# A change to a kernel

A Trainium2 kernel in raw Bass. Each change is traced through the code before it is run; then its result is given, and at the end why.

## The inputs

From the reference program:

~~~python
kernel_name = 'mk_vit_tower_d1_tok_img256_r4_701a72'
~~~

The reference program's inputs, by name, type and shape:

~~~text
x: float32 [2, 1, 1024, 64]
L0_tok_d_gamma_batched: float32 [1024, 1024]
L0_tok_Wq: float32 [64, 64]
L0_tok_bq: float32 [64]
L0_tok_Wk: float32 [64, 64]
L0_tok_bk: float32 [64]
L0_tok_Wv: float32 [64, 64]
L0_tok_bv: float32 [64]
L0_tok_Wo: float32 [64, 64]
L0_tok_bo: float32 [64]
L0_tok_prelu_a: float32 []
L0_attn_E: float32 [64, 256]
L0_attn_Dx: float32 [256, 64]
L0_attn_Dy: float32 [256, 64]
L0_ffn_gate_w: float32 [64, 8]
L0_ffn_gate_b: float32 [8]
L0_ffn_w1: float32 [8, 64, 256]
L0_ffn_b1: float32 [8, 256]
L0_ffn_w2: float32 [8, 256, 64]
L0_ffn_b2: float32 [8, 64]
~~~

## The kernel

This version passes the check below. Parts that the changes do not touch are left out, as marked.

~~~python
import concourse.bass as bass
from concourse import mybir
from contextlib import ExitStack
B, T, D = 2, 1024, 64
N = 256
NE, F = 8, 256
P = 128
NT = T // P
HALF = T // 2
CAP = (5 * B * T) // (4 * NE)
SLOTS = NE * CAP
KS = CAP // 64
PAIRS = NE // 2
DECAY = 0.97
TILE_DECAY = DECAY ** P
WARM = 6
WARM_SCATTER = 50
LN_EPS, L1_EPS = 1e-5, 1e-12
BIG = 1e35
PROJ = [("wq", 2 * D), ("wk", 2 * D), ("wv", D), ("bq", 1), ("bk", 1), ("bv", D)]
PARAMS = [("wo", 2 * D), ("bo", D), ("dxt", N), ("dyt", N), ("et", 2 * D), ("a", 1), ("b1", 2 * NE), ("b2", PAIRS * D), ("gate", 2 * NE), ("gb", NE)]
CONSTS = [("ident", P), ("ident97", P), ("upper", P), ("tri", P), ("near", P), ("prev", P),
          ("grow", 1), ("decay", 1), ("first", NT * NE), ("base", NT * NE), ("halves", 2)]
def place(tau):
    return 2 * (tau % 4) + tau // 4
GROUPS = [(0, 0, 8), (1, 0, 4), (1, 4, 2), (1, 6, 2)]
RECURRENCE = ([("wo", 0, 9), ("prelu", 0, 20), ("centre", 0, 20), ("norm", 0, 30), ("norm", 1, 5), ("vt", 0, 16), ("vt", 1, 6)]
              + [("dx", n, 7) for n in range(4)]
              + [("usum", 0, 10), ("usum", 1, 10), ("clamp", 0, 22), ("beta", 0, 32), ("scan", 0, 13), ("at", 0, 26), ("scan", 1, 13),
                 ("at", 1, 24), ("wt", 0, 7), ("wt", 1, 7)]
              + [("chunk", j, 12) for j in range(NT)] + [("aT", 0, 20)] + [("dy", n, 9) for n in range(4)]
              + [("q", 0, 45), ("q", 1, 20), ("h2", 0, 22), ("h3", 0, 40), ("gate", 0, 30), ("slots", 0, 15)])
EXPERTS = ([("xt", 0, 130), ("up", 0, 25), ("xt", 1, 10), ("up", 1, 25)]
           + sum([[("down", p, 20), ("xt", p + 2, 10), ("up", p + 2, 25)] for p in range(PAIRS - 2)], [])
           + [("down", PAIRS - 2, 20), ("down", PAIRS - 1, 20), ("gather", 0, 0)])
MIXING_START = 10
MIXING_FILL = 14
def mixing_units(b):
    return ([("proj", b, i) for i in range(4)] + [("score", b, 0), ("score", b, 1), ("proj", b, 4)]
            + [("score", b, i) for i in range(2, 2 * NT)])
UNITS = {(b, name, i): n + b * (2 * NT + 5) for b in range(B) for n, (name, _, i) in enumerate(mixing_units(b))}
UNIT_LIST = sum([mixing_units(b) for b in range(B)], [])
def program_order():
    mixing = [[("x", b, 0), ("x", b, 1)] + mixing_units(b) + [("retained", b, 0)] for b in range(B)]
    at, timed = 0, []
    for name, i, share in RECURRENCE + EXPERTS:
        timed.append((at, (name, 0, i)))
        at += share
    at = MIXING_START
    for stage in mixing[1]:
        timed.append((at, stage))
        at += MIXING_FILL
    for name, i, share in RECURRENCE + EXPERTS:
        timed.append((at, (name, 1, i)))
        at += share
        if name == "slots":
            timed.append((at, ("prob", 0, 0)))
            timed.append((at, ("finish", 0, 0)))
    for n in range(1, len(GROUPS)):
        timed.append((at, ("finish", 1, n)))
    return mixing[0] + [stage for _, stage in sorted(timed, key=lambda entry: entry[0])]
ORDER = program_order()
def columns(table):
    at, out = 0, {}
    for name, width in table:
        out[name] = (at, at + width)
        at += width
    return out, at
ACOL, AWIDTH = columns(PROJ)
PCOL, PWIDTH = columns(PARAMS)
CCOL, CWIDTH = columns(CONSTS)
def build(nc, x2, wa, gammaT, params, consts, w1, w2, out, slots_in, slots_out):
    f32, f32r, bf16, i32 = mybir.dt.float32, mybir.dt.float32r, mybir.dt.bfloat16, mybir.dt.int32
    ALU = mybir.AluOpType
    ACT = mybir.ActivationFunctionType
    AX = mybir.AxisListType.X
    ctx = ExitStack()
    with ctx:
        def sb(name, shape, dt=f32):
            return ctx.enter_context(nc.sbuf_tensor(name, shape, dt))
        def pb(name, shape, dt=f32):
            return ctx.enter_context(nc.psum_tensor(name, shape, dt))
        def sem(name):
            return ctx.enter_context(nc.semaphore(name))
        def ts(j):
            return slice(j * P, (j + 1) * P)
        def hs(i):
            return slice(i * HALF, (i + 1) * HALF)
        def both(name, shape, dt=f32):
            return [sb(f"{name}_{b}", shape, dt) for b in range(B)]
        def small(name):
            return [sb(name, [P, NT, D]), small_room(name).rearrange("p (j d) -> p j d", d=D)]
        def flat(name):
            return [sb(name, [P, HALF]), small_room(name)]
        def small_room(name):
            k = small_used[0]
            small_used[0] += 1
            if k < NG:
                return gs[:, k, :]
            if k < NG + 4:
                return x_sb[(k - NG) // 2][:, hs(k % 2)]
            return sb(name + "_1", [P, HALF])[:, :]
        def in_gamma(name, shape, lo, pattern, **sizes):
            chunks = shape[1] * shape[2] // T
            view = gam[:, lo:lo + chunks, :] if pattern is None else gam[:, lo:lo + chunks, :].rearrange("p a t -> p (a t)").rearrange(pattern, **sizes)
            return [sb(name, shape), view]
# ... lines 107 to 113 left out
        par = sb("par", [P, PWIDTH])
        cst = sb("cst", [P, CWIDTH])
        warm = sb("warm", [P, HALF], bf16)
        w1_hilo = sb("w1_hilo", [P, NE, F], f32r)
# ... lines 118 to 129 left out
        hm = hm_all[:, :].rearrange("p (a g c t) -> p a g c t", a=2, g=2, c=2)
# ... lines 131 to 135 left out
        NG = 6
# ... lines 137 to 149 left out
        flat_ = "p a t -> p (a t)"
# ... lines 151 to 156 left out
        h3 = both("h3", [P, NT, D])
# ... lines 158 to 163 left out
        NC = 40
        col_sb = both("col_sb", [P, NC, NT])
        ring2 = pb("S01", [P, T])
        S2 = pb("S2", [P, HALF])
        S = [ring2[:, 0:HALF], ring2[:, HALF:T], S2[:, :]]
        R = pb("R", [P, HALF])
        M0 = [pb("M0", [P, HALF]), S2]
        M3 = [pb("M3", [P, HALF]), R]
        AB = [pb("AB", [P, T]), ring2]
        ABh = [[AB[b][:, 0:HALF], AB[b][:, HALF:T]] for b in range(B)]
        def pcol(name, lo=0, hi=P):
            a, z = PCOL[name]
            return par[lo:hi, a:z]
        def ccol(name):
            a, z = CCOL[name]
            return cst[:, a:z]
        DXB = [[M0[b][:, :], M3[b][:, :], ABh[b][0], ABh[b][1]] for b in range(B)]
        DYB = [[ABh[b][0], ABh[b][1], M0[b][:, :], ABh[b][0]] for b in range(B)]
        XTB = AB[0][:, 0:KS * P]
        UPB = [[M0[0]], [S2, ring2[:, 0:HALF], ring2[:, HALF:T], M0[0]]]
        DNB = [[M3[0][:, 0:CAP]], [R[:, 0:CAP], M3[0][:, 0:CAP]]]
        def over(col, n):
            return col.unsqueeze(2).to_broadcast([P, NT, n])
        d_x = [sem(f"d_x{b}") for b in range(B)]
        d_wa, d_par, d_cst, d_w1, d_w2 = (sem(n) for n in ("d_wa", "d_par", "d_cst", "d_w1", "d_w2"))
        d_gam = [sem(f"d_gam{i}") for i in range(NT)]
        d_zero, d_out = sem("d_zero"), sem("d_out")
        d_scatter = [sem(f"d_scatter{b}") for b in range(B)]
        d_xb = [[sem(f"d_xb{b}{p}") for p in range(PAIRS)] for b in range(B)]
        d_yb = [sem(f"d_yb{b}") for b in range(B)]
        d_gather = [sem(f"d_gather{g}") for g in range(len(GROUPS))]
        s_set = sem("s_set")
        s_bfc = sem("s_bfc")
        s_etc = sem("s_etc")
        s_whi, s_wlo = sem("s_whi"), sem("s_wlo")
# ... lines 199 to 220 left out
        s_h3t, s_h3tev = sem("s_h3t"), sem("s_h3tev")
        s_lg, s_lgev, s_dl, s_ex = sem("s_lg"), sem("s_lgev"), sem("s_dl"), sem("s_ex")
        s_oh, s_cum, s_cumev, s_slot = sem("s_oh"), sem("s_cum"), sem("s_cumev"), sem("s_slot")
        s_xt, s_xthi, s_xtlo = sem("s_xt"), sem("s_xthi"), sem("s_xtlo")
        s_up, s_hma, s_hmd = sem("s_up"), sem("s_hma"), sem("s_hmd")
# ... lines 226 to 229 left out
        SET_WARM, SET_ZERO, SET_BIG = 1, 3, 5
        block = ctx.enter_context(nc.Block())
        @block.sync
        def _(sp):
# ... lines 234 to 237 left out
            sp.dma_start(x_sb[1][:, :], x2[1]).then_inc(d_x[1], 16)
            sp.dma_start(par[:, :], params).then_inc(d_par, 16)
            sp.dma_start(cst[:, :], consts).then_inc(d_cst, 16)
            for g in range(2):
# ... lines 242 to 244 left out
            for b in range(B):
                rows = slots_in[b].rearrange("(p r) d -> p (r d)", p=P)
                for k in range(4):
                    sp.dma_start(rows[:, k * CAP:(k + 1) * CAP], yg[b][:, 0:KS, :].rearrange("p j d -> p (j d)")).then_inc(d_zero, 16)
            for b in range(B):
                sp.wait_ge(d_scatter[b], 16 * NT)
# ... lines 251 to 253 left out
                for p in range(PAIRS):
                    for g in range(2):
                        for twice in range(2):
                            sp.dma_start(xb[p][64 * g:64 * g + 64, :, twice, :], src[g, p]).then_inc(d_xb[b][p], 16)
                dst = slots_out[b].rearrange("(g e p k) d -> g e p (k d)", g=2, e=PAIRS, p=64)
                for p in range(PAIRS):
# ... lines 260 to 262 left out
            for n, (b, first, tiles) in enumerate(GROUPS):
                sp.wait_ge(s_fin, n + 1)
                for f in range(2):
                    lo, hi = f * HALF + first // 2 * P, f * HALF + (first + tiles) // 2 * P
                    sp.dma_start(out[b, lo:hi, :].rearrange("(j p) d -> p j d", p=P),
                                 fin[b][:, first + f:first + tiles:2, :]).then_inc(d_out, 16)
            sp.wait_ge(d_out, 16 * 2 * len(GROUPS))
        @block.gpsimd
        def _(pool):
            nc.gpsimd.memset(warm[:, :], 0.0).then_inc(s_set, 1)
            for b in range(B):
                nc.gpsimd.memset(yg[b][:, :, :], 0.0).then_inc(s_set, 1)
            nc.gpsimd.memset(ones[:, :], 1.0).then_inc(s_set, 1)
            nc.gpsimd.memset(big[:, :], BIG).then_inc(s_set, 1)
            def scaled_l(b, i):
                c = col_sb[b]
                pool.wait_ge(s_cl, b + 1)
                nc.gpsimd.tensor_tensor(lbc[b][:, :, :], hc[b][:, :, :], over(c[:, 21, :], D), ALU.mult).then_inc(s_lb, 1)
                nc.gpsimd.tensor_tensor(lb[b][:, :, :], hc[b][:, :, :], over(c[:, 20, :], D), ALU.mult).then_inc(s_lb, 1)
            def scatter(b, i):
                if b == 0:
                    pool.wait_ge(d_zero, 16 * 4 * B)
                pool.wait_ge(s_slot, b + 1)
                pool.wait_ge(s_h3, b + 1)
                for j in range(NT):
                    nc.gpsimd.indirect_dma_start(
                        slots_in[b], bass.IndirectOffsetOnAxis(ap=slot_i[b][:, j:j + 1], axis=0),
                        h3[b][:, j, :], None, bounds_check=SLOTS - 1, oob_is_err=False).then_inc(d_scatter[b], 16)
            def gather(b, i):
                pool.wait_ge(s_set, SET_ZERO)
                pool.wait_ge(d_zero, 16 * 4 * B)
                pool.wait_ge(d_yb[b], 16 * 2 * PAIRS)
                for n, (gb, first, tiles) in enumerate(GROUPS):
                    if gb != b:
                        continue
                    for j in range(first, first + tiles):
                        nc.gpsimd.indirect_dma_start(
                            yg[b][:, j, :], None, slots_out[b],
                            bass.IndirectOffsetOnAxis(ap=slot_i[b][:, j:j + 1], axis=0),
                            bounds_check=SLOTS - 1, oob_is_err=False).then_inc(d_gather[n], 16)
            def second_copy(b, i):
                if i == 0:
                    pool.wait_ge(s_r, b + 1)
                    nc.gpsimd.tensor_tensor(vn[b][:, :, 1, :], hc[b][:, :, :], over(col_sb[b][:, 4, :], D), ALU.mult).then_inc(s_vn2, 1)
# ... lines 307 to 311 left out
        def _(act):
            fn = nc.scalar.activation
            def split(b, i):
                if b == 0 and i == 0:
                    act.wait_ge(d_wa, 16)
                    fn(wa_hilo[:, :], wa_sb[:, 0:5 * D], ACT.Copy).then_inc(s_whi, 1)
                act.wait_ge(d_x[b], 16)
                if b > 0:
                    act.wait_ge(s_proj, 5 * b)
                fn(x_hi[:, hs(i)], x_sb[b][:, hs(i)], ACT.Copy).then_inc(s_xhi, 1)
            def proj(b, i):
                if i == 4:
                    return
                act.wait_ge(s_proj, 5 * b + i + 1)
                dst, bias = (q_hi, ACOL["bq"][0]) if i % 2 == 0 else (k_hilo, ACOL["bk"][0])
                fn(dst[:, hs(i // 2)], S[UNITS[b, "proj", i] % 3], ACT.Identity, bias=wa_sb[:, bias:bias + 1]).then_inc(s_hi, 1)
            def retained(b, i):
                act.wait_ge(s_gv, NT * (b + 1))
                fn(ret[b][:, :], R[:, :], ACT.Copy).then_inc(s_ret, 1)
                if b == 0:
                    act.wait_ge(d_par, 16)
                    fn(dx_hilo[:, :], pcol("dxt"), ACT.Copy).then_inc(s_whi, 1)
                else:
                    act.wait_ge(d_w1, 32)
                    fn(w1_hilo[:, :, :], w1_raw, ACT.Copy).then_inc(s_whi, 1)
            def half_root(b, k):
                c = col_sb[b]
                act.wait_ge(s_var[k], b + 1)
                fn(c[:, 30 + k, :], c[:, 25 + k, :], ACT.Sqrt, scale=0.25).then_inc(s_root[k], 1)
            def centre(b, i):
                act.wait_ge(s_hc, b + 1)
                fn(sq[b][:, :, :], hc[b][:, :, :], ACT.Square).then_inc(s_hsq, 1)
            def norm(b, k):
                half_root(b, k)
            def vt(b, i):
                act.wait_ge(s_vt, 2 * b + i + 1)
                fn(vh[b][:, hs(i)], ABh[b][i], ACT.Copy).then_inc(s_vhi, 1)
            def dx(b, n):
                act.wait_ge(s_dx, 4 * b + n + 1)
                fn(w[b][:, n % 2, hs(n // 2)], DXB[b][n], ACT.Relu).then_inc(s_u, 1)
            def turned(b, g):
                act.wait_ge(s_wt, 4 * b + g + 1)
                tiles = 2 if g < 3 else 1
                fn(wT[b][:, 2 * g:2 * g + tiles, :].rearrange("p j n -> p (j n)"),
                   ABh[b][g % 2][:, 0:tiles * 2 * P], ACT.Copy).then_inc(s_wtev, 1)
            def chunk(b, j):
                if j in (1, 3):
                    turned(b, j // 2 + 2)
            def aT_(b, i):
                act.wait_ge(s_a, b + 1)
                fn(aT2[b][:, :], M0[b][:, :], ACT.Square).then_inc(s_aev, 1)
                fn(aT[b][:, :], M0[b][:, :], ACT.Copy).then_inc(s_aev, 1)
                half_root(b, 2)
            def q(b, i):
                if i == 0:
                    act.wait_ge(s_q, b + 1)
                    fn(sq[b][:, :, :].rearrange("p j d -> p (j d)"), M3[b][:, :], ACT.Square).then_inc(s_qsq, 1)
                else:
                    half_root(b, 3)
            def h2(b, i):
                act.wait_ge(s_h2, b + 1)
                fn(sq[b][:, :, :], h2c[b][:, :, :], ACT.Square).then_inc(s_h2sq, 1)
            def h3_(b, i):
                half_root(b, 4)
                act.wait_ge(s_h3t, b + 1)
                fn(h3T[b][:, :], ABh[b][0], ACT.Copy).then_inc(s_h3tev, 1)
            act.wait_ge(s_set, SET_WARM)
            fn(junk[:, :], warm[:, 0:1], ACT.Sqrt)
            def slots_split(b, p):
                n = PAIRS * b + p
                act.wait_ge(s_xt, n + 1)
                if n >= 2:
                    act.wait_ge(s_up, 4 * n - 4)
                fn(xbT_hi[:, n % 2, :, :, :].rearrange("d k g s -> d (k g s)"), XTB, ACT.Copy).then_inc(s_xthi, 1)
            def up(b, p):
                n = PAIRS * b + p
                for g in range(2):
                    act.wait_ge(s_up, 4 * n + 2 * g + 1)
                    if n >= 2:
                        act.wait_ge(s_dn, n - 1)
                    a = PCOL["b1"][0] + 2 * (p + PAIRS * g)
                    banks = UPB[b]
                    fn(hm[:, n % 2, g, 0, :], banks[2 * g % len(banks)][:, 0:CAP], ACT.Relu, bias=par[:, a:a + 1]).then_inc(s_hma, 1)
            def slots(b, i):
                if b == B - 1:
                    for a in range(B):
                        act.wait_ge(s_dl, a + 1)
                        fn(ex[a][:, :, :], lg[a][:, :, :], ACT.Exp).then_inc(s_ex, 1)
            mine = {"x": split, "proj": proj, "retained": retained, "centre": centre, "norm": norm, "vt": vt, "dx": dx, "wt": turned,
                    "chunk": chunk, "aT": aT_, "q": q, "h2": h2, "h3": h3_, "slots": slots, "xt": slots_split, "up": up}
            for stage, b, i in ORDER:
                if stage in mine:
                    mine[stage](b, i)
        @block.vector
        def _(dve):
            count = [0]
            def link(ins):
                count[0] += 1
                ins.then_inc(s_chain, 1)
                dve.wait_ge(s_chain, count[0])
            tt, tsc, stt = nc.vector.tensor_tensor, nc.vector.tensor_scalar, nc.vector.scalar_tensor_tensor
            reduce = nc.vector.tensor_reduce
            def inverse_root(b, k, dst, signal=None):
                c = col_sb[b]
                v, half, r0, t = c[:, 25 + k, :], c[:, 30 + k, :], c[:, 35, :], c[:, 36, :]
                dve.wait_ge(s_root[k], b + 1)
                link(nc.vector.reciprocal(r0, half))
                link(tt(t, r0, v, ALU.mult))
                link(stt(t, t, 0.25, half, ALU.mult, ALU.add))
                if signal is None:
                    link(nc.vector.reciprocal(dst, t))
                else:
                    nc.vector.reciprocal(dst, t).then_inc(signal, 1)
                    dve.wait_ge(signal, b + 1)
            def low(dst, src, hi, half=slice(0, P)):
                return tt(dst[half, :], src[half, :], hi[half, :].bitcast(f32), ALU.subtract)
            upper = slice(D, P)
            def split(b, i):
                if b == 0 and i == 0:
                    dve.wait_ge(s_whi, 1)
                    low(wa_hilo[:, :], wa_sb[:, 0:5 * D], wa_hilo[:, :], upper).then_inc(s_wlo, 1)
                dve.wait_ge(s_xhi, 2 * b + i + 1)
                low(x_lo[:, hs(i)], x_sb[b][:, hs(i)], x_hi[:, hs(i)]).then_inc(s_xlo, 1)
# ... lines 435 to 449 left out
            def score(b, i):
                s, f = divmod(i, 2)
                n = 2 * NT * b + i
                dve.wait_ge(d_gam[s], 16)
                dve.wait_ge(s_score, n + 1)
                if n >= NG:
                    dve.wait_ge(s_gv, (n - NG) // 2 + 1)
                tt(gs[:, n % NG, :], S[UNITS[b, "score", i] % 3], gam[:, s, hs(f)], ALU.mult).then_inc(s_gs, 1)
            def retained(b, i):
                if b > 0:
                    dve.wait_ge(s_whi, 3)
                    low(w1_hilo[:, :, :], w1_raw, w1_hilo[:, :, :], upper).then_inc(s_wlo, 1)
                    return
                dve.wait_ge(s_whi, 2)
# ... lines 464 to 472 left out
            def prelu(b, i):
                dve.wait_ge(s_mix, b + 1)
                bo = pcol("bo").unsqueeze(1).to_broadcast([P, NT, D])
                tt(y1[b][:, :, :], M0[b][:, :].rearrange("p (j d) -> p j d", d=D), bo, ALU.add).then_inc(s_y, 1)
                dve.wait_ge(s_y, b + 1)
                link(tsc(y2[b][:, :, :], y1[b][:, :, :], 0.0, pcol("a"), ALU.min, ALU.mult))
                link(stt(h[b][:, :, :], y1[b][:, :, :], 0.0, y2[b][:, :, :], ALU.max, ALU.add))
            def centre(b, i):
                c = col_sb[b]
                link(reduce(c[:, 0, :], h[b][:, :, :], AX, ALU.add))
                link(tsc(c[:, 1, :], c[:, 0, :], 1.0 / D, None, ALU.mult))
                tt(hc[b][:, :, :], h[b][:, :, :], over(c[:, 1, :], D), ALU.subtract).then_inc(s_hc, 1)
            def norm(b, k):
                c = col_sb[b]
                if k == 0:
                    dve.wait_ge(s_hsq, b + 1)
                    link(reduce(c[:, 2, :], sq[b][:, :, :], AX, ALU.add))
                    tsc(c[:, 25, :], c[:, 2, :], 1.0 / D, LN_EPS, ALU.mult, ALU.add).then_inc(s_var[0], 1)
                    tsc(c[:, 3, :], c[:, 2, :], 1.0 / D, None, ALU.mult)
                    dve.wait_ge(s_var[0], b + 1)
                    inverse_root(b, 0, c[:, 4, :], s_r)
                    tt(vn[b][:, :, 0, :], hc[b][:, :, :], over(c[:, 4, :], D), ALU.mult).then_inc(s_vn, 1)
                else:
                    link(tt(c[:, 5, :], c[:, 4, :], c[:, 4, :], ALU.mult))
                    link(tt(c[:, 5, :], c[:, 5, :], c[:, 3, :], ALU.mult))
                    tsc(c[:, 26, :], c[:, 5, :], LN_EPS, None, ALU.add).then_inc(s_var[1], 1)
                    dve.wait_ge(s_var[1], b + 1)
            def vt(b, i):
                dve.wait_ge(s_vhi, 2 * b + i + 1)
                low(vl[b][:, hs(i)], ABh[b][i], vh[b][:, hs(i)]).then_inc(s_vlo, 1)
            def dx(b, n):
                if n % 2 == 0:
                    return
                f = n // 2
                dve.wait_ge(s_u, 4 * b + n + 1)
                tt(yT[b][:, 0, hs(f)], w[b][:, 0, hs(f)], w[b][:, 1, hs(f)], ALU.add).then_inc(s_us, 1)
            def usum(b, i):
                if i == 0:
                    return
                c = col_sb[b]
                inverse_root(b, 1, c[:, 6, :])
                link(tt(c[:, 7, :], c[:, 4, :], c[:, 6, :], ALU.mult))
                dve.wait_ge(s_usum, b + 1)
                cm = c[:, 8, :].rearrange("p (f j) -> p j f", f=2)
                link(tsc(cm, M3[b][:, 0:NT].rearrange("p (j f) -> p j f", f=2), 1.0 / L1_EPS, 1.0, ALU.mult, ALU.min))
                nc.vector.tensor_tensor_scan(c[:, 9, :], ones8[:, :], c[:, 8, :], 0.0, ALU.mult, ALU.add).then_inc(s_cm, 1)
            def clamp(b, i):
                c = col_sb[b]
                U = M3[b][:, 0:NT]
                M = M3[b][:, NT:2 * NT].rearrange("p (f j) -> p j f", f=2)
# ... lines 523 to 528 left out
                link(stt(c[:, 20, :], c[:, 7, :], ccol("grow"), c[:, 11, :], ALU.mult, ALU.mult))
                tsc(c[:, 21, :], c[:, 20, :], TILE_DECAY, None, ALU.mult).then_inc(s_cl, 1)
                link(tsc(c[:, 12, :], c[:, 11, :], ccol("decay"), None, ALU.mult))
            def scan(b, i):
                dve.wait_ge(s_abc, b + 1)
                lo, hi = (1, HALF) if i == 0 else (HALF, T)
                for n in range(2):
                    nc.vector.tensor_tensor_scan(w[b][:, n, lo:hi], AB[b][:, lo - 1:hi - 1], w[b][:, n, lo:hi],
                                                 w[b][:, n, lo - 1:lo], ALU.mult, ALU.add).then_inc(s_w, 1)
            def at(b, i):
                mask = ccol("upper").unsqueeze(1).to_broadcast([P, 4, P])
                dve.wait_ge(s_at, 2 * b + i + 1)
                src = (M0 if i == 0 else M3)[b][:, :].rearrange("p (j t) -> p j t", t=P)
                tt(att[b][:, 4 * i:4 * i + 4, :], src, mask, ALU.mult).then_inc(s_att, 1)
            def chunk(b, j):
                if j == NT - 1:
                    return
                dve.wait_ge(s_c, (NT - 1) * b + j + 1)
                if j == 0:
                    nc.vector.tensor_copy(state[b][:, 1, :], M3[b][:, 0:2 * D]).then_inc(s_st, 1)
                else:
                    dve.wait_ge(s_st, (NT - 1) * b + j)
                    stt(state[b][:, j + 1, :], state[b][:, j, :], TILE_DECAY, M3[b][:, 0:2 * D],
                        ALU.mult, ALU.add).then_inc(s_st, 1)
            def aT_(b, i):
                c = col_sb[b]
                link(tt(c[:, 13, :], c[:, 12, :], c[:, 12, :], ALU.mult))
                dve.wait_ge(s_sa, b + 1)
                tt(c[:, 14, :], c[:, 13, :], M3[b][:, 0:NT], ALU.mult).then_inc(s_saev, 1)
                dve.wait_ge(s_saev, b + 1)
                tsc(c[:, 27, :], c[:, 14, :], 1.0 / D, LN_EPS, ALU.mult, ALU.add).then_inc(s_var[2], 1)
            def dy(b, n):
                dve.wait_ge(s_dy, 4 * b + n + 1)
                stt(yT[b][:, n % 2, hs(n // 2)], DYB[b][n], 0.0, w[b][:, n % 2, hs(n // 2)], ALU.max, ALU.mult).then_inc(s_yy, 1)
            def q(b, i):
                c = col_sb[b]
                if i == 0:
# ... lines 566 to 571 left out
                    link(tt(c[:, 18, :], c[:, 18, :], c[:, 17, :], ALU.mult))
                    tsc(c[:, 28, :], c[:, 18, :], 1.0 / D, LN_EPS, ALU.mult, ALU.add).then_inc(s_var[3], 1)
                    dve.wait_ge(s_var[3], b + 1)
                else:
                    inverse_root(b, 3, c[:, 19, :])
                    link(tt(c[:, 19, :], c[:, 19, :], c[:, 16, :], ALU.mult))
                    tt(pq[b][:, :, :], M3[b][:, :].rearrange("p (j d) -> p j d", d=D), over(c[:, 19, :], D), ALU.mult).then_inc(s_p, 1)
            def h2(b, i):
                c = col_sb[b]
                dve.wait_ge(s_p, b + 1)
                tt(h2c[b][:, :, :], hc[b][:, :, :], pq[b][:, :, :], ALU.add).then_inc(s_h2, 1)
                dve.wait_ge(s_h2sq, b + 1)
                link(reduce(c[:, 22, :], sq[b][:, :, :], AX, ALU.add))
                tsc(c[:, 29, :], c[:, 22, :], 1.0 / D, LN_EPS, ALU.mult, ALU.add).then_inc(s_var[4], 1)
                dve.wait_ge(s_var[4], b + 1)
            def h3_(b, i):
                c = col_sb[b]
                inverse_root(b, 4, c[:, 23, :])
                tt(h3[b][:, :, :], h2c[b][:, :, :], over(c[:, 23, :], D), ALU.mult).then_inc(s_h3, 1)
            def gates(b, i):
                c = col_sb[b]
                dve.wait_ge(s_lg, b + 1)
# ... lines 594 to 606 left out
                link(reduce(c[:, 38, :], key[b][:, :, :], AX, ALU.add))
            def slots(b, i):
                c = col_sb[b]
                dve.wait_ge(s_cum, b + 1)
                v4 = "p (j f) e -> p j f e"
                tt(key[b][:, :, :].rearrange(v4, f=2), M0[b][:, 0:NT * NE].rearrange("p (f j e) -> p j f e", f=2, e=NE),
                   oh[b][:, :, :].rearrange(v4, f=2), ALU.mult).then_inc(s_cumev, 1)
                dve.wait_ge(s_cumev, b + 1)
                link(reduce(c[:, 39, :], key[b][:, :, :], AX, ALU.add))
                link(stt(c[:, 38, :], c[:, 39, :], -1.0, c[:, 38, :], ALU.add, ALU.add))
                link(tsc(c[:, 39, :], c[:, 39, :], float(CAP), float(2 * SLOTS), ALU.is_gt, ALU.mult))
                tt(slot_i[b][:, :], c[:, 38, :], c[:, 39, :], ALU.add).then_inc(s_slot, 1)
            def probabilities(b, i):
                for b in range(B):
                    c = col_sb[b]
                    dve.wait_ge(s_ex, b + 1)
                    link(reduce(c[:, 0, :], ex[b][:, :, :], AX, ALU.add))
                    link(nc.vector.reciprocal(c[:, 2, :], c[:, 0, :]))
                    link(tt(fin[b][:, :, :], h2c[b][:, :, :], over(c[:, 1, :], D), ALU.add))
            def slots_split(b, p):
                n = PAIRS * b + p
                dve.wait_ge(s_xthi, n + 1)
                flat_ = "d k g s -> d (k g s)"
                low(xbT_lo[:, n % 2, :, :, :].rearrange(flat_), XTB, xbT_hi[:, n % 2, :, :, :].rearrange(flat_)).then_inc(s_xtlo, 1)
            def up(b, p):
                n = PAIRS * b + p
                for g in range(2):
                    dve.wait_ge(s_up, 4 * n + 2 * g + 2)
                    if n >= 2:
                        dve.wait_ge(s_dn, n - 1)
                    a = PCOL["b1"][0] + 2 * (p + PAIRS * g) + 1
                    banks = UPB[b]
                    tsc(hm[:, n % 2, g, 1, :], banks[(2 * g + 1) % len(banks)][:, 0:CAP], par[:, a:a + 1], 0.0,
                        ALU.add, ALU.max).then_inc(s_hmd, 1)
            def down(b, p):
                dve.wait_ge(s_dn, PAIRS * b + p + 1)
                if b > 0:
                    dve.wait_ge(d_yb[b - 1], 16 * 2 * PAIRS)
                a = PCOL["b2"][0] + p * D
                b2 = par[:, a:a + D].unsqueeze(1).to_broadcast([P, KS, D])
                src = DNB[b][p % len(DNB[b])].rearrange("p (k d) -> p k d", d=D)
                tt(yb_sb[:, p, :, :], src, b2, ALU.add).then_inc(s_yb, 1)
            def finish(_, n):
                b, first, tiles = GROUPS[n]
                c = col_sb[b]
                t4 = slice(first, first + tiles)
                y, pos, mask, rep = yg[b][:, t4, :], fpos[:, 0:tiles, :], fmask[:, 0:tiles, :], frep[:, 0:tiles, :]
                z = fin[b][:, t4, :]
                dve.wait_ge(d_gather[n], 16 * tiles)
# ... lines 656 to 671 left out
        def _(pe):
            mm = nc.tensor.matmul
            def bank_free(n):
                if n < 3:
                    return
                name, b, i = UNIT_LIST[n - 3]
                if name == "score":
                    pe.wait_ge(s_gs, 2 * NT * b + i + 1)
                elif i == 4:
                    pe.wait_ge(s_v, b + 1)
                else:
                    pe.wait_ge(s_lo, 4 * b + i + 1)
            def twice(dst, hilo, hi, lo):
                mm(dst, hilo, hi, start=True, stop=False)
                return mm(dst, hilo, lo, start=False, stop=True)
# ... lines 687 to 701 left out
            def retained_part(b, s):
                if s == 0:
                    pe.wait_ge(s_v, b + 1)
                if s == 0 and b > 0:
                    pe.wait_ge(s_ret, b)
                pe.wait_ge(s_gs, 16 * b + 2 * s + 2)
                for f in range(2):
                    last = mm(R[D * f:D * f + D, :], v_sb[:, s, :], gs[:, (16 * b + 2 * s + f) % NG, :],
                              start=(s == 0), stop=(s == NT - 1))
                last.then_inc(s_gv, 1)
            def score(b, i):
                s, f = divmod(i, 2)
                if i in (0, 1, NT):
                    pe.wait_ge(s_lo, 4 * b + {0: 2, 1: 3, NT: 4}[i])
                n = UNITS[b, "score", i]
                bank_free(n)
                twice(S[n % 3], k_hilo[:, ts(s)], q_hi[:, hs(f)], q_lo[:, hs(f)]).then_inc(s_score, 1)
                if f == 1 and s >= 1:
                    retained_part(b, s - 1)
            def retained(b, i):
                retained_part(b, NT - 1)
            def wo(b, i):
                pe.wait_ge(s_ret, b + 1)
                if b == 0:
                    pe.wait_ge(d_par, 16)
                    pe.wait_ge(d_cst, 16)
                    pe.wait_ge(s_set, SET_BIG)
                for j in range(4):
                    last = mm(M0[b][:, ts(j)], ret[b][:, ts(j)], pcol("wo"), start=True, stop=True)
                last.then_inc(s_mix, 1)
            def vt(b, i):
                pe.wait_ge(s_vn, b + 1)
                pe.wait_ge(s_vn2, b + 1)
                for tau in range(4 * i, 4 * i + 4):
                    tile = vn[b][:, place(tau), :, :].rearrange("p g d -> p (g d)")
                    last = nc.tensor.transpose(ABh[b][i][:, ts(tau % 4)], tile, ccol("ident"))
                last.then_inc(s_vt, 1)
            def dx(b, n):
                f, c = divmod(n, 2)
                if n == 0:
                    pe.wait_ge(s_wlo, 2)
                    pe.wait_ge(s_y, b + 1)
                if c == 0:
                    pe.wait_ge(s_vlo, 2 * b + f + 1)
                twice(DXB[b][n], dx_hilo[:, ts(c)], vh[b][:, hs(f)], vl[b][:, hs(f)]).then_inc(s_dx, 1)
            def usum(b, i):
                pe.wait_ge(s_us, 2 * b + i + 1)
                pe.wait_ge(s_u, 4 * b + 2)
                for tau in range(4 * i, 4 * i + 4):
                    last = mm(M3[b][:, place(tau):place(tau) + 1], yT[b][:, 0, ts(tau)], ones[:, :], start=True, stop=True)
                if i == 1:
                    last.then_inc(s_usum, 1)
            def clamp(b, i):
                pe.wait_ge(s_cm, b + 1)
                cm, run = col_sb[b][:, 8, :], col_sb[b][:, 9, :]
                mm(M3[b][:, NT:2 * NT], ccol("near"), cm, start=True, stop=False)
                mm(M3[b][:, NT + 1:2 * NT], ccol("prev"), cm[:, 0:NT - 1], start=False, stop=False)
                mm(M3[b][:, NT + 2:2 * NT], big[:, :], run[:, 0:NT - 2], start=False, stop=True).then_inc(s_m, 1)
            def beta(b, i):
                pe.wait_ge(s_beta, b + 1)
                pe.wait_ge(s_u, 4 * b + 4)
                for tau in range(NT):
                    k = place(tau)
                    last = mm(ABh[b][tau // 4][:, ts(tau % 4)], col_sb[b][:, 11, k:k + 1].to_broadcast([P, P]), ccol("ident97"),
                              start=True, stop=True)
                last.then_inc(s_abc, 1)
            def at(b, i):
                pe.wait_ge(s_w, 4 * b + 2 * i + 2)
                if i == 0:
                    pe.wait_ge(s_u, 4 * b + 1)
                if i == 1:
                    pe.wait_ge(s_beta, b + 1)
                for tau in range(4 * i, 4 * i + 4):
                    for c in range(2):
                        last = mm((M0 if i == 0 else M3)[b][:, ts(tau % 4)], w[b][:, c, ts(tau)], w[b][:, c, ts(tau)],
                                  start=(c == 0), stop=(c == 1))
                last.then_inc(s_at, 1)
            def turned(b, g):
                if g >= 2:
                    pe.wait_ge(s_wtev, 4 * b + g - 1)
                else:
                    pe.wait_ge(s_w, 4 * b + 4)
                for j in range(2 * g, min(2 * g + 2, NT - 1)):
                    for c in range(2):
                        at_ = (j % 2) * 2 * P + c * P
                        last = nc.tensor.transpose(ABh[b][g % 2][:, at_:at_ + P], w[b][:, c, ts(j)], ccol("ident"))
                last.then_inc(s_wt, 1)
# ... lines 789 to 811 left out
            def aT_(b, i):
                pe.wait_ge(s_aev, 2 * b + 1)
                pe.wait_ge(s_st, (NT - 1) * (b + 1))
                for j in range(4):
                    last = mm(M3[b][:, 2 * j:2 * j + 2], aT2[b][:, ts(j)], ccol("halves"), start=True, stop=True)
                last.then_inc(s_sa, 1)
            def dy(b, n):
                f, c = divmod(n, 2)
                if n == 0:
                    pe.wait_ge(s_aev, 2 * b + 2)
                    pe.wait_ge(s_wtev, 4 * b + 4)
                if n == 3:
                    pe.wait_ge(s_yy, 4 * b + 1)
                a = PCOL["dyt"][0] + c * P
                mm(DYB[b][n], par[D * f:D * f + D, a:a + P], aT[b][D * f:D * f + D, :], start=True, stop=True).then_inc(s_dy, 1)
            def q(b, i):
                if i == 1:
                    return
                pe.wait_ge(s_etc, 1)
                pe.wait_ge(s_saev, b + 1)
                pe.wait_ge(s_yy, 4 * b + 4)
                for tau in range(NT):
                    for c in range(2):
                        k = place(tau)
                        last = mm(M3[b][:, k * D:(k + 1) * D], yT[b][:, c, ts(tau)], etc[:, c, :], start=(c == 0), stop=(c == 1))
                last.then_inc(s_q, 1)
            def h3_(b, i):
                pe.wait_ge(s_h3, b + 1)
                for j in range(4):
                    last = nc.tensor.transpose(ABh[b][0][:, ts(j)], h3[b][:, 2 * j:2 * j + 2, :].rearrange("p f d -> p (f d)"), ccol("ident"))
                last.then_inc(s_h3t, 1)
            def gates(b, i):
                pe.wait_ge(s_h3tev, b + 1)
                pe.wait_ge(s_p, b + 1)
                pe.wait_ge(s_qsq, b + 1)
                for j in range(4):
                    last = mm(M3[b][:, 2 * j * NE:(2 * j + 2) * NE], h3T[b][:, ts(j)], pcol("gate"), start=True, stop=True)
                last.then_inc(s_lg, 1)
            def slots(b, i):
                pe.wait_ge(s_bfc, 2)
                pe.wait_ge(s_oh, b + 1)
                terms = [(M0[b][:, 0:NT * NE].rearrange("p (f j e) -> p f j e", f=2, e=NE), tri_bf,
                          oh[b][:, :, :].rearrange("p (j f) e -> p f j e", f=2))]
                for tau in range(NT - 1):
                    k, n = place(tau), NT - 1 - tau
                    terms.append((M0[b][:, (tau + 1) * NE:NT * NE].rearrange("p (j e) -> p j e", e=NE), ones_bf,
                                  oh[b][:, k:k + 1, :].to_broadcast([P, n, NE])))
                for a in range(b):
                    for k in range(NT):
                        terms.append((M0[b][:, 0:NT * NE].rearrange("p (j e) -> p j e", e=NE), ones_bf,
                                      oh[a][:, k:k + 1, :].to_broadcast([P, NT, NE])))
                for n, (dst, lhs, rhs) in enumerate(terms):
                    last = mm(dst, lhs[:, :], rhs, start=(n == 0), stop=(n == len(terms) - 1))
                last.then_inc(s_cum, 1)
            pe.wait_ge(s_set, SET_WARM)
            for i in range(WARM):
                mm(M0[0][:, :], warm[:, 0:P], warm[:, :], start=True, stop=True)
            def slots_turned(b, p):
                n = PAIRS * b + p
                if p == 0 and b == 0:
                    pe.wait_ge(s_h3tev, 1)
                if p == 0 and b == B - 1:
                    for i in range(WARM_SCATTER):
                        mm(ring2[:, 0:HALF], warm[:, 0:P], warm[:, :], start=True, stop=True)
                pe.wait_ge(d_xb[b][p], 64)
                if n > 0:
                    pe.wait_ge(s_xtlo, n)
                if n > 0 and b == 0:
                    pe.wait_ge(s_xthi, n)
                for k in range(KS):
                    tile = xb[p][:, k, :, :].rearrange("p g d -> p (g d)")
                    last = nc.tensor.transpose(XTB[:, k * P:(k + 1) * P], tile, ccol("ident"))
                last.then_inc(s_xt, 1)
            def up(b, p):
                n = PAIRS * b + p
                banks = UPB[b]
                if p == 0:
                    pe.wait_ge(s_wlo, 3)
                    pe.wait_ge(s_cumev, b + 1)
                    pe.wait_ge(s_lgev, b + 1)
                if p == 0 and b > 0:
                    pe.wait_ge(s_h3tev, B)
                    pe.wait_ge(s_hma, 2 * PAIRS)
                    pe.wait_ge(s_hmd, 2 * PAIRS)
                pe.wait_ge(s_xtlo, n + 1)
                for g in range(2):
                    for c in range(2):
                        before = 4 * p + 2 * g + c - len(banks)
                        if before >= 0:
                            pe.wait_ge(s_hma if before % 2 == 0 else s_hmd, 2 * PAIRS * b + before // 2 + 1)
                        flat_ = "d k s -> d (k s)"
                        twice(banks[(2 * g + c) % len(banks)][:, 0:CAP], w1_hilo[:, p + PAIRS * g, ts(c)],
                              xbT_hi[:, n % 2, :, g, :], xbT_lo[:, n % 2, :, g, :]).then_inc(s_up, 1)
            def down(b, p):
                n = PAIRS * b + p
                banks = DNB[b]
                if p == 0:
                    pe.wait_ge(d_w2, 16)
                pe.wait_ge(s_hma, 2 * n + 2)
                pe.wait_ge(s_hmd, 2 * n + 2)
                if n >= len(banks):
                    pe.wait_ge(s_yb, n - len(banks) + 1)
                for k in range(KS):
                    for c in range(2):
                        for g in range(2):
                            last = mm(banks[p % len(banks)][64 * g:64 * g + 64, k * D:(k + 1) * D], hm[:, n % 2, g, c, k * D:(k + 1) * D],
                                      w2_sb[:, p + PAIRS * g, c, :], start=(c == 0), stop=(c == 1))
                last.then_inc(s_dn, 1)
            mine = {"proj": proj, "score": score, "retained": retained, "wo": wo, "vt": vt, "dx": dx, "usum": usum, "clamp": clamp,
                    "beta": beta, "at": at, "wt": turned, "chunk": chunk, "aT": aT_, "dy": dy, "q": q, "h3": h3_,
                    "gate": gates, "slots": slots, "xt": slots_turned, "up": up, "down": down}
            for stage, b, i in ORDER:
                if stage in mine:
                    mine[stage](b, i)
def constants(np):
    out = np.zeros((P, CWIDTH), np.float32)
    def put(name, value):
        out[:, CCOL[name][0]:CCOL[name][1]] = value
    s, t = np.arange(P)[:, None], np.arange(P)[None, :]
    put("ident", (s == t))
    put("ident97", DECAY * (s == t))
    put("upper", (s < t))
    put("tri", (s <= t))
    def power(k):
        return np.where(k >= 3, BIG, (DECAY / L1_EPS) ** np.clip(k, 0, 2).astype(np.float64))
    put("near", np.where(s < t, power(t - 1 - s), 0.0))
# ... lines 938 to 945 left out
def kernel(**inputs):
# ... lines 947 to 955 left out
    twice = lambda w: np.concatenate([w, w], axis=0)
# ... lines 957 to 962 left out
    def put(name, value, hi=P):
        params[0:hi, PCOL[name][0]:PCOL[name][1]] = value
    def on_both_halves(w):
        out = np.zeros((2 * w.shape[0], 2 * w.shape[1]), f)
        out[:w.shape[0], :w.shape[1]] = w
        out[w.shape[0]:, w.shape[1]:] = w
        return out
# ... lines 970 to 985 left out
    aps = {n: nc.dram_tensor(n, a.shape, f32, kind="ExternalInput").ap() for n, a in arrays.items()}
    out = nc.dram_tensor("out", (B, T, D), f32, kind="ExternalOutput").ap()
    slots_in = [nc.dram_tensor(f"slots_in{b}", (SLOTS, D), f32, kind="Internal").ap() for b in range(B)]
    slots_out = [nc.dram_tensor(f"slots_out{b}", (SLOTS, D), f32, kind="Internal").ap() for b in range(B)]
# ... lines 990 to 993 left out
~~~

## The check

Each version is built for the chip and then run in the instruction-level simulator with its race detector on. The run must end, and the outputs must be finite and agree with the reference within bounds. A version can fail by a data race, a semaphore race, a deadlock, NaN or inf, wrong values, a read of memory that it has not written, or a refusal by the build. The simulator fills memory that was never written with NaN and refuses most reads of bytes that still belong to an earlier tile. The race detector takes semaphore waits and drains, with what follows from them, as order. Queue order serves between TensorE's matmuls and transposes, except in the row-tile case below; on another engine it does not order a compute instruction's write after an earlier compute instruction's read, whatever the distance. It also counts as data races, when nothing orders them, two engines on one PSUM bank and 32-partition quadrant, reads included; two matmuls from different row tiles of one tiling mode into one bank and quadrant; and two Pool instructions in which different Q7 cores both read or both write the same 16 partitions, the cores being counted from each operand's start partition. A wait on an engine's compute instruction covers its earlier compute instructions. Most reads of SBUF or PSUM bytes last written under another tensor's name are refused, padding included.

## Change 1, to the kernel above

~~~diff
--- before.py
+++ after.py
@@ -14,7 +14,7 @@
 DECAY = 0.97
 TILE_DECAY = DECAY ** P
 WARM = 6
-WARM_SCATTER = 50
+WARM_BLOCKS, WARM_BLOCK = 5, 8
 LN_EPS, L1_EPS = 1e-5, 1e-12
 BIG = 1e35
 PROJ = [("wq", 2 * D), ("wk", 2 * D), ("wv", D), ("bq", 1), ("bk", 1), ("bv", D)]
@@ -29,12 +29,13 @@
               + [("usum", 0, 10), ("usum", 1, 10), ("clamp", 0, 22), ("beta", 0, 32), ("scan", 0, 13), ("at", 0, 26), ("scan", 1, 13),
                  ("at", 1, 24), ("wt", 0, 7), ("wt", 1, 7)]
               + [("chunk", j, 12) for j in range(NT)] + [("aT", 0, 20)] + [("dy", n, 9) for n in range(4)]
-              + [("q", 0, 45), ("q", 1, 20), ("h2", 0, 22), ("h3", 0, 40), ("gate", 0, 30), ("slots", 0, 15)])
-EXPERTS = ([("xt", 0, 130), ("up", 0, 25), ("xt", 1, 10), ("up", 1, 25)]
-           + sum([[("down", p, 20), ("xt", p + 2, 10), ("up", p + 2, 25)] for p in range(PAIRS - 2)], [])
-           + [("down", PAIRS - 2, 20), ("down", PAIRS - 1, 20), ("gather", 0, 0)])
+              + [("q", 0, 45), ("q", 1, 20), ("h2", 0, 22), ("h3", 0, 40), ("gate", 0, 30), ("slots", 0, 130)])
+EXPERTS = [sum([[("xt", p, 10), ("up", p, 45), ("down", p, 20)] for p in range(PAIRS)], []) + [("gather", 0, 0)],
+           [("warm", i, 0) for i in range(WARM_BLOCKS)] + [("xt", 0, 10)]
+           + sum([[("xt", p + 1, 10)] * (p + 1 < PAIRS) + [("up", p, 25)] + [("down", p - 1, 20)] * (p > 0) for p in range(PAIRS)], [])
+           + [("down", PAIRS - 1, 20), ("gather", 0, 0)]]
 MIXING_START = 10
-MIXING_FILL = 14
+MIXING_FILL = 8
 def mixing_units(b):
     return ([("proj", b, i) for i in range(4)] + [("score", b, 0), ("score", b, 1), ("proj", b, 4)]
             + [("score", b, i) for i in range(2, 2 * NT)])
@@ -43,18 +44,19 @@
 def program_order():
     mixing = [[("x", b, 0), ("x", b, 1)] + mixing_units(b) + [("retained", b, 0)] for b in range(B)]
     at, timed = 0, []
-    for name, i, share in RECURRENCE + EXPERTS:
+    for name, i, share in RECURRENCE + EXPERTS[0]:
         timed.append((at, (name, 0, i)))
         at += share
-    at = MIXING_START
+    end, at = at, MIXING_START
     for stage in mixing[1]:
         timed.append((at, stage))
         at += MIXING_FILL
-    for name, i, share in RECURRENCE + EXPERTS:
+    for name, i, share in RECURRENCE + EXPERTS[1]:
         timed.append((at, (name, 1, i)))
         at += share
         if name == "slots":
-            timed.append((at, ("prob", 0, 0)))
+            timed.append((at, ("prob", 1, 0)))
+            at = max(at, end)
             timed.append((at, ("finish", 0, 0)))
     for n in range(1, len(GROUPS)):
         timed.append((at, ("finish", 1, n)))
@@ -180,7 +182,7 @@
         DXB = [[M0[b][:, :], M3[b][:, :], ABh[b][0], ABh[b][1]] for b in range(B)]
         DYB = [[ABh[b][0], ABh[b][1], M0[b][:, :], ABh[b][0]] for b in range(B)]
         XTB = AB[0][:, 0:KS * P]
-        UPB = [[M0[0]], [S2, ring2[:, 0:HALF], ring2[:, HALF:T], M0[0]]]
+        UPB = [[M0[0][:, :], ABh[0][0], ABh[0][1], M0[0][:, :]], [S2[:, :], ring2[:, 0:HALF], ring2[:, HALF:T], M0[0][:, :]]]
         DNB = [[M3[0][:, 0:CAP]], [R[:, 0:CAP], M3[0][:, 0:CAP]]]
         def over(col, n):
             return col.unsqueeze(2).to_broadcast([P, NT, n])
@@ -390,8 +392,7 @@
                     if n >= 2:
                         act.wait_ge(s_dn, n - 1)
                     a = PCOL["b1"][0] + 2 * (p + PAIRS * g)
-                    banks = UPB[b]
-                    fn(hm[:, n % 2, g, 0, :], banks[2 * g % len(banks)][:, 0:CAP], ACT.Relu, bias=par[:, a:a + 1]).then_inc(s_hma, 1)
+                    fn(hm[:, n % 2, g, 0, :], UPB[b][2 * g][:, 0:CAP], ACT.Relu, bias=par[:, a:a + 1]).then_inc(s_hma, 1)
             def slots(b, i):
                 if b == B - 1:
                     for a in range(B):
@@ -635,9 +636,7 @@
                     if n >= 2:
                         dve.wait_ge(s_dn, n - 1)
                     a = PCOL["b1"][0] + 2 * (p + PAIRS * g) + 1
-                    banks = UPB[b]
-                    tsc(hm[:, n % 2, g, 1, :], banks[(2 * g + 1) % len(banks)][:, 0:CAP], par[:, a:a + 1], 0.0,
-                        ALU.add, ALU.max).then_inc(s_hmd, 1)
+                    tsc(hm[:, n % 2, g, 1, :], UPB[b][2 * g + 1][:, 0:CAP], par[:, a:a + 1], 0.0, ALU.add, ALU.max).then_inc(s_hmd, 1)
             def down(b, p):
                 dve.wait_ge(s_dn, PAIRS * b + p + 1)
                 if b > 0:
@@ -866,41 +865,44 @@
             pe.wait_ge(s_set, SET_WARM)
             for i in range(WARM):
                 mm(M0[0][:, :], warm[:, 0:P], warm[:, :], start=True, stop=True)
+            def keep_warm(b, i):
+                if i == 0:
+                    pe.wait_ge(s_h3tev, B)
+                for k in range(WARM_BLOCK):
+                    mm(ring2[:, 0:HALF], warm[:, 0:P], warm[:, :], start=True, stop=True)
+            def hidden_read(unit):
+                pe.wait_ge(s_hma if unit % 2 == 0 else s_hmd, unit // 2 + 1)
             def slots_turned(b, p):
                 n = PAIRS * b + p
-                if p == 0 and b == 0:
+                if n == 0:
                     pe.wait_ge(s_h3tev, 1)
-                if p == 0 and b == B - 1:
-                    for i in range(WARM_SCATTER):
-                        mm(ring2[:, 0:HALF], warm[:, 0:P], warm[:, :], start=True, stop=True)
+                elif b == 0 or p == 0:
+                    hidden_read(4 * n - 3)
+                    hidden_read(4 * n - 2)
+                else:
+                    pe.wait_ge(s_xtlo, n)
                 pe.wait_ge(d_xb[b][p], 64)
-                if n > 0:
-                    pe.wait_ge(s_xtlo, n)
-                if n > 0 and b == 0:
-                    pe.wait_ge(s_xthi, n)
                 for k in range(KS):
                     tile = xb[p][:, k, :, :].rearrange("p g d -> p (g d)")
                     last = nc.tensor.transpose(XTB[:, k * P:(k + 1) * P], tile, ccol("ident"))
                 last.then_inc(s_xt, 1)
             def up(b, p):
                 n = PAIRS * b + p
-                banks = UPB[b]
                 if p == 0:
                     pe.wait_ge(s_wlo, 3)
                     pe.wait_ge(s_cumev, b + 1)
                     pe.wait_ge(s_lgev, b + 1)
-                if p == 0 and b > 0:
-                    pe.wait_ge(s_h3tev, B)
-                    pe.wait_ge(s_hma, 2 * PAIRS)
-                    pe.wait_ge(s_hmd, 2 * PAIRS)
                 pe.wait_ge(s_xtlo, n + 1)
                 for g in range(2):
                     for c in range(2):
-                        before = 4 * p + 2 * g + c - len(banks)
-                        if before >= 0:
-                            pe.wait_ge(s_hma if before % 2 == 0 else s_hmd, 2 * PAIRS * b + before // 2 + 1)
-                        flat_ = "d k s -> d (k s)"
-                        twice(banks[(2 * g + c) % len(banks)][:, 0:CAP], w1_hilo[:, p + PAIRS * g, ts(c)],
+                        u = 2 * g + c
+                        if u == 0 and n > 0 and (b == 0 or p == 0):
+                            hidden_read(4 * n - 1)
+                        elif u == 3 and (b == 0 or p == 0):
+                            hidden_read(4 * n if b == 0 else 4 * n - 1)
+                        elif b > 0 and p > 0:
+                            hidden_read(4 * n + u - 4)
+                        twice(UPB[b][u][:, 0:CAP], w1_hilo[:, p + PAIRS * g, ts(c)],
                               xbT_hi[:, n % 2, :, g, :], xbT_lo[:, n % 2, :, g, :]).then_inc(s_up, 1)
             def down(b, p):
                 n = PAIRS * b + p
@@ -919,7 +921,7 @@
                 last.then_inc(s_dn, 1)
             mine = {"proj": proj, "score": score, "retained": retained, "wo": wo, "vt": vt, "dx": dx, "usum": usum, "clamp": clamp,
                     "beta": beta, "at": at, "wt": turned, "chunk": chunk, "aT": aT_, "dy": dy, "q": q, "h3": h3_,
-                    "gate": gates, "slots": slots, "xt": slots_turned, "up": up, "down": down}
+                    "gate": gates, "slots": slots, "warm": keep_warm, "xt": slots_turned, "up": up, "down": down}
             for stage, b, i in ORDER:
                 if stage in mine:
                     mine[stage](b, i)
~~~

### Trace

1. Hunks in order.
 - `WARM_SCATTER` becomes `WARM_BLOCKS, WARM_BLOCK = 5, 8`.
 - The share of `slots` becomes 130; `EXPERTS` becomes a list of two lists; `MIXING_FILL` goes from 14 to 8.
 - `program_order` uses `EXPERTS[0]` and `EXPERTS[1]`, renames the `prob` stage to batch 1, and holds `finish 0` back to `end`.
 - `UPB` gets four APs per batch. Batch 0 now uses M0[0], ABh[0][0], ABh[0][1], M0[0].
 - ACT and DVE `up` index `UPB[b][2 * g]` and `UPB[b][2 * g + 1]`.
 - PE gains `keep_warm` (ring2 first half) and `hidden_read` (`s_hma`, `s_hmd`). `slots_turned` and `up` get new waits, and the `s_xthi`, `s_h3tev` and full-count waits leave.
 - The PE table gains "warm".

2. Order. Recurrence shares up to `slots` sum to 607, so batch 0's `slots` is at 607 and its first `xt` at 737. Each expert pair takes 75: xt 737, 812, 887, 962; up 747, 822, 897, 972; down 792, 867, 942, 1017; gather at 1037 = `end`. Batch 1's mixing has 24 stages from 10 in steps of 8, the last at 194, so its `wo` is at 202. Its h3 is at 739, gate at 779, slots at 809, prob at 939. Then `at = max(at, end)` gives 1037. The sort is stable, so 1037 holds gather(0), finish(0,0), five warm stages, then xt(1,0), followed by xt1 up0, xt2 up1 down0, xt3 up2 down1, up3 down2, down3.

3. Does the shorter offset, 202, mix counts of one semaphore between batches? Counts such as `s_w >= 4 * b + 2 * i + 2` require all of batch 0's increments first. The two scans are at 208 and 247 for batch 0, 410 and 449 for batch 1. `turned` spans 284 to about 334 against 486 onward. `s_st` spans 298 to 394 against 500. No printed stage group of one semaphore spans 202, so batch 0's increments come first in the queues.

4. Do the banks of the two recurrences meet? Batch 0 uses M0, M3 and AB; batch 1's mixing and recurrence use ring2, S2 and R. `wo(1)` waits `s_ret` 2, which follows `s_gv` 16, and that follows every `s_gs` read of the ring. The faster filling changes no owner.

5. XTB against the new UPB. CAP is 320 and KS is 5, so XTB covers columns 0 to 639 of AB[0]: all of ABh[0][0] and 128 columns of ABh[0][1]. Does `up(0,0)` unit 1 overwrite XTB while it is read? ACT copies it and signals `s_xthi`; DVE waits for that, subtracts and signals `s_xtlo`. PE `up` has `pe.wait_ge(s_xtlo, n + 1)` before any unit, so both readers are done.

6. The reverse: does xt(n) overwrite unread hidden units? For n = 1, `hidden_read(1)` is `s_hmd >= 1` (unit 1, DVE, g = 0) and `hidden_read(2)` is `s_hma >= 2` (unit 2, ACT, g = 1). For n = 3 they are units 9 and 10: `s_hmd >= 5`, `s_hma >= 6`. For n = 4 (batch 1, p = 0), units 13 and 14: `s_hmd >= 7`, `s_hma >= 8`. Each n adds two to both semaphores, so the mapping `unit // 2 + 1` names the right read. The removed `s_xthi` wait is implied by `s_xtlo`, which PE already waited on in `up(n - 1)`.

7. M0[0] holds units 0 and 3 in batch 0. Unit 0 of n = 0: `s_cumev >= 1` covers DVE's slot read of M0[0]. Unit 3: `hidden_read(4 * n)` gives `s_hma >= 2n + 1`, the ACT read of unit 0 of the same n. Unit 0 of n = 2: `hidden_read(7)` gives `s_hmd >= 4`, unit 3 of n = 1. PE, ACT and DVE therefore take this bank in turn, as the Trainium skill's page "PSUM — Partial Sum Buffer" demands per bank and quadrant.

8. Can unit 3's wait hang? ACT's g = 0 read needs `s_up >= 4n + 1`, already issued by unit 0, and for n >= 2 `s_dn >= n - 1`. Batch 0 now issues xt, up, down per pair, so down(n - 2) precedes up(n) on PE. `down(0,p)` needs `s_yb >= n`; DVE's down(n - 1) stands before its xt(n). The cycle is open.

9. Batch 1, first `up` (n = 4). Unit 0 writes S2: `s_cumev >= 2` covers DVE's read of M0[1]. Unit 1 writes ring2's first half: `keep_warm` 0 waited `s_h3tev` 2 on this same queue, and the warm matmuls in between are PE instructions, for which queue order serves. Unit 2 writes ring2's second half, ABh[1][1], whose last reader is DVE `dy` 1, covered by `s_yy >= 8` in `q(1)`. Unit 3 writes M0[0]: `hidden_read(15)` is `s_hmd >= 8`, its last reader. So the removed full-count waits are replaced where they matter.

10. Batch 1, p = 1 to 3: `hidden_read(4 * n + u - 4)`; n = 5 gives units 16 to 19, n = 7 units 24 to 27, the same four banks one pair earlier. No unit writes AB[0] there, so xt needs only `s_xtlo` n, and that is the branch taken.

11. Prefetch in batch 1: does xt2 (n = 6) ahead of up1 overfill the two-deep `xbT`? ACT waits `s_up >= 20`, all units of n = 0 to 4, and up0 (n = 4) precedes xt2 on PE. For n = 5 it is 16, and for n = 7 it is 24, issued by up1. DVE's `xbT_lo` write follows through `s_xthi`. ACT's up2 needs `s_dn >= 5`; down0 is issued before up2. down3 (n = 7) needs `s_yb >= 6`, from DVE down1. Each awaited producer stands earlier in the common order.

12. Batch 1's h3 (739), gate (779) and slots (809) fall between batch 0's expert stages. PE h3 writes ring2 and gate writes R, slots S2, while batch 0's experts hold M0, M3 and AB. `ex` needs `s_dl`, whose lines are left out; its order against DVE gates is unchanged. `probabilities` overwrites its argument `b` in a loop, so naming batch 1 alters nothing, and it runs at 939 after ACT's Exp at 809.

13. DVE finish(0,0) stands ahead of xt(1,0) and blocks on `d_gather[0]`. Gather(0) needs `d_yb[0]`, from SP's stores after DVE down(0,3) at 1017; Pool's scatter(1) comes before it and needs `s_slot` 2, from 809. Nothing there needs a later DVE instruction. SP's lines 251 to 253 are left out and not touched.

14. Operands: each UPB entry is a PSUM AP of 512 fp32 columns, sliced to 320, one bank. `s_yb` keeps R and M3[0] alternating: n = 4 follows `s_lgev` 2, n = 5 needs `s_yb >= 4`. No new SBUF space is taken.

15. Weighing. No access was found without an ordering line and no cycle of waits. The riskiest new access is `up(0,p)` writing ABh[0][0] and ABh[0][1] over XTB; `pe.wait_ge(s_xtlo, n + 1)` closes it one way, `hidden_read(4 * n - 3)` and `hidden_read(4 * n - 2)` the other. What remains is aliasing in the unseen allocation lines under the tighter order. The forecast is that the version passes.

Verdict before the run: it passes the check (chance of passing: 85 in 100).

### Result

The version passed the check.

## Why change 1 passed

A near version deadlocked:

~~~text
DeadlockException: Deadlock detected!
simulate(): machine quiescent with 15 timeline(s) still parked — deadlock:
  Core 0: DVE waits for PL, PL waits for SP, SP waits for DVE.
  Core 0: DVE is stuck at I-1067 (TensorTensor, kernel.py:656): d_gather0 (Sem129) is 0 and must be >= 128. PL I-224 (DMACopy, kernel.py:299) would add 16, but comes 1 instruction after I-223, where PL is stuck; 7 more instructions would add to it.
  Core 0: PL i
~~~

From that version to this one (the hunks that bear on the fault; 7 others are left out):

~~~diff
--- before.py
+++ after.py
@@ -30,10 +30,11 @@
                  ("at", 1, 24), ("wt", 0, 7), ("wt", 1, 7)]
               + [("chunk", j, 12) for j in range(NT)] + [("aT", 0, 20)] + [("dy", n, 9) for n in range(4)]
-              + [("q", 0, 45), ("q", 1, 20), ("h2", 0, 22), ("h3", 0, 40), ("gate", 0, 30), ("slots", 0, 15)])
-EXPERTS = ([("xt", 0, 200), ("up", 0, 25), ("xt", 1, 10), ("up", 1, 25)]
-           + sum([[("down", p, 20), ("xt", p + 2, 10), ("up", p + 2, 25)] for p in range(PAIRS - 2)], [])
-           + [("down", PAIRS - 2, 20), ("down", PAIRS - 1, 20), ("gather", 0, 0)])
+              + [("q", 0, 45), ("q", 1, 20), ("h2", 0, 22), ("h3", 0, 40), ("gate", 0, 30), ("slots", 0, 130)])
+EXPERTS = [sum([[("xt", p, 10), ("up", p, 45), ("down", p, 20)] for p in range(PAIRS)], []) + [("gather", 0, 0)],
+           [("warm", i, 0) for i in range(WARM_BLOCKS)] + [("xt", 0, 10)]
+           + sum([[("xt", p + 1, 10)] * (p + 1 < PAIRS) + [("up", p, 25)] + [("down", p - 1, 20)] * (p > 0) for p in range(PAIRS)], [])
+           + [("down", PAIRS - 1, 20), ("gather", 0, 0)]]
 MIXING_START = 10
-MIXING_FILL = 14
+MIXING_FILL = 8
 def mixing_units(b):
     return ([("proj", b, i) for i in range(4)] + [("score", b, 0), ("score", b, 1), ("proj", b, 4)]
@@ -44,16 +45,17 @@
     mixing = [[("x", b, 0), ("x", b, 1)] + mixing_units(b) + [("retained", b, 0)] for b in range(B)]
     at, timed = 0, []
-    for name, i, share in RECURRENCE + EXPERTS:
+    for name, i, share in RECURRENCE + EXPERTS[0]:
         timed.append((at, (name, 0, i)))
         at += share
-    at = MIXING_START
+    end, at = at, MIXING_START
     for stage in mixing[1]:
         timed.append((at, stage))
         at += MIXING_FILL
-    for name, i, share in RECURRENCE + EXPERTS:
+    for name, i, share in RECURRENCE + EXPERTS[1]:
         timed.append((at, (name, 1, i)))
         at += share
         if name == "slots":
-            timed.append((at, ("prob", 0, 0)))
+            timed.append((at, ("prob", 1, 0)))
+            at = max(at, end)
             timed.append((at, ("finish", 0, 0)))
     for n in range(1, len(GROUPS)):
~~~

The change could most easily have broken at the place of `("finish", 0, 0)` in the common order. DVE runs that order strictly, and `finish` waits `d_gather[n]`. The gather waits `d_yb[b]`, which counts SP stores fed by DVE's own `down(0,p)`. So `finish(0,0)` must come after `down(0,3)`.

In the near version `xt` has share 200. Batch 0's stages then fall at down2 992, down3 1012, gather 1032. Batch 1 starts its recurrence at 10 + 24 × 14 = 346, its `slots` is at 953, and `finish(0,0)` is at 968. DVE therefore blocks before down2 and down3. The message shows this ring: DVE waits for PL, PL for SP, SP for DVE, with `d_gather0` at 0 and 128 needed (16 × 8).

The kernel before the change, with share 130, put down3 at 942 and the gather at 962, just ahead of 968.

In the new version `finish(0,0)` would stand at 939, before down2 at 942 and down3 at 1017. The line `at = max(at, end)` moves it to 1037. There the stable sort keeps the gather ahead of it, since the gather was appended earlier. The deciding rule comes from the code (in-order DVE issue with waits); the message confirms the ring.

On a chip. No chip run of this version is shown, and a pass in the simulator leaves that open.

The trace in hindsight. The forecast was right. One sentence of step 3 is false: "No printed stage group of one semaphore spans 202" does not hold for batch 0's expert stages, which span 225 (`xt` 737 to 962, `up` 747 to 972, `down` 792 to 1017). The conclusion of step 3 stands, because `at = max(at, end)` holds batch 1's experts back to 1037, after all of them. Steps 2 and 13 decided it: step 2 recounted the downs to 1017 and put gather and `finish(0,0)` both at 1037 with a stable sort, and step 13 followed `d_gather[0]` back through `d_yb[0]` to "DVE down(0,3) at 1017". Step 15 named the XTB overlap as riskiest instead; its waits do hold, but the near run broke on the order that step 13 covered. Step 12 leaned on left-out lines for `s_dl`. Step 13 named SP's left-out lines 251 to 253, but the stores to `slots_out` that it leaned on fall in lines 260 to 262, which are left out as well. The pass settles, for the simulator, the doubt of step 15 about aliasing in unseen allocations.

To carry over. When stages of two batches are merged by time offsets into one order, recompute the offsets and check that a stage waiting on a gather still follows, on the same engine, every stage that feeds that gather.
